# Pool's edge-gather phase: unrolled groups, head rows gathered straight into place, and a limit on gathers in flight

A Trainium2 kernel in raw Bass, reviewed for correctness before it was run.

## The reference

~~~python
import numpy as np
import jax
import jax.numpy as jnp
def _softmax(x, axis=-1):
    return jax.nn.softmax(x, axis=axis)
def _gelu(x):
    return jax.nn.gelu(x, approximate=True)
def _silu(x):
    return jax.nn.silu(x)
def _sigmoid(x):
    return jax.nn.sigmoid(x)
def _layernorm(x, axis=-1, eps=1e-05):
    m = jnp.mean(x, axis=axis, keepdims=True)
    v = jnp.var(x, axis=axis, keepdims=True)
    return (x - m) / jnp.sqrt(v + eps)
def _scatter_add(tgt, idx, src, axis=0):
    return tgt.at[idx].add(src)
def _segment_sum(src, seg, n):
    return jax.ops.segment_sum(src, seg, n)
kernel_name = 'mk_metaformer_d1_conv_nchw256_r4_77b506'
def setup_inputs(seed: int=0):
    np.random.seed(seed)
    _w = jnp.asarray
    def _rec_inputs():
        import jax
        import jax.numpy as jnp
        _gk = jax.random.key(seed)
        x = -0.0003482 + 1 * jax.random.normal(jax.random.fold_in(_gk, 1), (32, 64, 48, 48), jnp.float32)
        return x
    x = _rec_inputs()
    def _L0_conv_setup():
        import jax, jax.numpy as jnp
        import numpy as np
        GAMMA = 2
        EPS = 1e-08
        key = jax.random.key(seed)
        k1, k2 = jax.random.split(key, 2)
        B, C, H, W = (32, 64, 48, 48)
        x = jax.random.normal(k1, (B, C, H, W), jnp.float32)
        Wc = jax.random.normal(k2, (C, C), jnp.float32) * (1.0 / np.sqrt(C))
        bc = jnp.zeros((C,), jnp.float32)
        return {'x': x, 'Wc': Wc, 'bc': bc}
    _L0_conv_all = _L0_conv_setup()
    _L0_conv_in = {k: v for k, v in _L0_conv_all.items() if k in ('Wc', 'bc')}
    del _L0_conv_all
    def _L0_ffn_setup():
        import jax, jax.numpy as jnp
        import numpy as np
        B, N, D = (16, 1024, 64)
        NUM_EXPERTS, TOP_K, HEADS = (4, 2, 4)
        N_EDGES = 262144
        LN_EPS = 1e-05
        def _layernorm(x, g, b):
            mu = x.mean(-1, keepdims=True)
            var = ((x - mu) ** 2).mean(-1, keepdims=True)
            return (x - mu) * jax.lax.rsqrt(var + LN_EPS) * g + b
        def _forward(x, edge_index, W_gat, att_src, att_dst, b_gat, ln_gamma, ln_beta, W1, b1, W2, b2):
            Bc, Nc, Dc = x.shape
            M = Bc * Nc
            x_flat = x.reshape(M, Dc)
            h = (x_flat @ W_gat).reshape(M, HEADS, NUM_EXPERTS)
            loops = jnp.arange(M, dtype=edge_index.dtype)
            src = jnp.concatenate([edge_index[0], loops])
            dst = jnp.concatenate([edge_index[1], loops])
            a_src = (h * att_src).sum(-1)
            a_dst = (h * att_dst).sum(-1)
            e = jax.nn.leaky_relu(a_src[src] + a_dst[dst], negative_slope=0.2)
            e_max = jax.ops.segment_max(e, dst, num_segments=M)
            ee = jnp.exp(e - e_max[dst])
            denom = jax.ops.segment_sum(ee, dst, num_segments=M)
            alpha = ee / (denom[dst] + 1e-16)
            msg = h[src] * alpha[:, :, None]
            agg = jax.ops.segment_sum(msg, dst, num_segments=M).reshape(M, HEADS * NUM_EXPERTS) + b_gat
            scores = _layernorm(agg, ln_gamma, ln_beta).reshape(M, HEADS, NUM_EXPERTS).mean(1)
            scores = scores.reshape(Bc, Nc, NUM_EXPERTS)
            topk_s, topk_i = jax.lax.top_k(scores, TOP_K)
            w = jax.nn.softmax(topk_s, axis=-1)
            out = jnp.zeros_like(x)
            for ei in range(NUM_EXPERTS):
                g = jnp.where(topk_i == ei, w, 0.0).sum(-1)
                hh = jax.nn.gelu(x @ W1[ei] + b1[ei], approximate=False)
                out = out + g[..., None] * (hh @ W2[ei] + b2[ei])
            return out
        key = jax.random.key(seed)
        ks = jax.random.split(key, 8)
        s = 0.05
        return {'x': jax.random.normal(ks[0], (B, N, D), jnp.float32), 'W_gat': jax.random.normal(ks[1], (D, HEADS * NUM_EXPERTS), jnp.float32) * s, 'att_src': jax.random.normal(ks[2], (HEADS, NUM_EXPERTS), jnp.float32) * s, 'att_dst': jax.random.normal(ks[3], (HEADS, NUM_EXPERTS), jnp.float32) * s, 'b_gat': jnp.zeros((HEADS * NUM_EXPERTS,), jnp.float32), 'ln_gamma': jnp.ones((HEADS * NUM_EXPERTS,), jnp.float32), 'ln_beta': jnp.zeros((HEADS * NUM_EXPERTS,), jnp.float32), 'W1': jax.random.normal(ks[4], (NUM_EXPERTS, D, 2 * D), jnp.float32) * s, 'b1': jnp.zeros((NUM_EXPERTS, 2 * D), jnp.float32), 'W2': jax.random.normal(ks[5], (NUM_EXPERTS, 2 * D, D), jnp.float32) * s, 'b2': jnp.zeros((NUM_EXPERTS, D), jnp.float32), 'edge_index': jax.random.randint(ks[6], (2, N_EDGES), 0, B * N, jnp.int32)}
    _L0_ffn_all = _L0_ffn_setup()
    _L0_ffn_in = {k: v for k, v in _L0_ffn_all.items() if k in ('W_gat', 'att_src', 'att_dst', 'b_gat', 'ln_gamma', 'ln_beta', 'W1', 'b1', 'W2', 'b2', 'edge_index')}
    del _L0_ffn_all
    return {'x': x, 'L0_conv_Wc': _L0_conv_in['Wc'], 'L0_conv_bc': _L0_conv_in['bc'], 'L0_ffn_W_gat': _L0_ffn_in['W_gat'], 'L0_ffn_att_src': _L0_ffn_in['att_src'], 'L0_ffn_att_dst': _L0_ffn_in['att_dst'], 'L0_ffn_b_gat': _L0_ffn_in['b_gat'], 'L0_ffn_ln_gamma': _L0_ffn_in['ln_gamma'], 'L0_ffn_ln_beta': _L0_ffn_in['ln_beta'], 'L0_ffn_W1': _L0_ffn_in['W1'], 'L0_ffn_b1': _L0_ffn_in['b1'], 'L0_ffn_W2': _L0_ffn_in['W2'], 'L0_ffn_b2': _L0_ffn_in['b2'], 'L0_ffn_edge_index': _L0_ffn_in['edge_index']}
def reference(x, L0_conv_Wc, L0_conv_bc, L0_ffn_W_gat, L0_ffn_att_src, L0_ffn_att_dst, L0_ffn_b_gat, L0_ffn_ln_gamma, L0_ffn_ln_beta, L0_ffn_W1, L0_ffn_b1, L0_ffn_W2, L0_ffn_b2, L0_ffn_edge_index):
    import jax
    import jax.numpy as jnp
    def _L0_conv_ref(x, Wc, bc):
        import jax, jax.numpy as jnp
        import numpy as np
        GAMMA = 2
        EPS = 1e-08
        B, C, H, W = x.shape
        P = H * W
        xf = x.reshape(B, C, P)
        nrm = jnp.maximum(jnp.sqrt(jnp.sum(xf * xf, axis=1)), EPS)
        xn = xf / nrm[:, None, :]
        s = jax.nn.relu(jnp.einsum('bcp,bcq->bpq', xn, xn)) ** GAMMA
        g = jnp.einsum('oc,bcp->bop', Wc, xf) + bc[None, :, None]
        out = jnp.einsum('bpq,bcq->bcp', s, g)
        return out.reshape(B, C, H, W)
    def _L0_ffn_ref(x, W_gat, att_src, att_dst, b_gat, ln_gamma, ln_beta, W1, b1, W2, b2, edge_index):
        import jax, jax.numpy as jnp
        import numpy as np
        B, N, D = (16, 1024, 64)
        NUM_EXPERTS, TOP_K, HEADS = (4, 2, 4)
        N_EDGES = 262144
        LN_EPS = 1e-05
        def _layernorm(x, g, b):
            mu = x.mean(-1, keepdims=True)
            var = ((x - mu) ** 2).mean(-1, keepdims=True)
            return (x - mu) * jax.lax.rsqrt(var + LN_EPS) * g + b
        def _forward(x, edge_index, W_gat, att_src, att_dst, b_gat, ln_gamma, ln_beta, W1, b1, W2, b2):
            Bc, Nc, Dc = x.shape
            M = Bc * Nc
            x_flat = x.reshape(M, Dc)
            h = (x_flat @ W_gat).reshape(M, HEADS, NUM_EXPERTS)
            loops = jnp.arange(M, dtype=edge_index.dtype)
            src = jnp.concatenate([edge_index[0], loops])
            dst = jnp.concatenate([edge_index[1], loops])
            a_src = (h * att_src).sum(-1)
            a_dst = (h * att_dst).sum(-1)
            e = jax.nn.leaky_relu(a_src[src] + a_dst[dst], negative_slope=0.2)
            e_max = jax.ops.segment_max(e, dst, num_segments=M)
            ee = jnp.exp(e - e_max[dst])
            denom = jax.ops.segment_sum(ee, dst, num_segments=M)
            alpha = ee / (denom[dst] + 1e-16)
            msg = h[src] * alpha[:, :, None]
            agg = jax.ops.segment_sum(msg, dst, num_segments=M).reshape(M, HEADS * NUM_EXPERTS) + b_gat
            scores = _layernorm(agg, ln_gamma, ln_beta).reshape(M, HEADS, NUM_EXPERTS).mean(1)
            scores = scores.reshape(Bc, Nc, NUM_EXPERTS)
            topk_s, topk_i = jax.lax.top_k(scores, TOP_K)
            w = jax.nn.softmax(topk_s, axis=-1)
            out = jnp.zeros_like(x)
            for ei in range(NUM_EXPERTS):
                g = jnp.where(topk_i == ei, w, 0.0).sum(-1)
                hh = jax.nn.gelu(x @ W1[ei] + b1[ei], approximate=False)
                out = out + g[..., None] * (hh @ W2[ei] + b2[ei])
            return out
        return _forward(x, edge_index, W_gat, att_src, att_dst, b_gat, ln_gamma, ln_beta, W1, b1, W2, b2)
    def _gn(v, G=32, eps=1e-05):
        B_, C_, H_, W_ = v.shape
        g = v.reshape(B_, G, C_ // G, H_, W_)
        m = jnp.mean(g, axis=(2, 3, 4), keepdims=True)
        s = jnp.var(g, axis=(2, 3, 4), keepdims=True)
        return ((g - m) / jnp.sqrt(s + eps)).reshape(v.shape)
    def _ln_c(v, eps=1e-06):
        m = jnp.mean(v, axis=1, keepdims=True)
        s = jnp.var(v, axis=1, keepdims=True)
        return (v - m) / jnp.sqrt(s + eps)
    def _ln_t(v, eps=1e-05):
        m = jnp.mean(v, axis=-1, keepdims=True)
        s = jnp.var(v, axis=-1, keepdims=True)
        return (v - m) / jnp.sqrt(s + eps)
    def _to_tokens(v):
        B_, C_, H_, W_ = v.shape
        return v.reshape(B_, C_, H_ * W_).transpose(0, 2, 1)
    def _from_tokens(t, like):
        B_, C_, H_, W_ = like.shape
        return t.transpose(0, 2, 1).reshape(B_, C_, H_, W_)
    x = x + _L0_conv_ref(_ln_c(x), L0_conv_Wc, L0_conv_bc)
    t = _to_tokens(x)
    t = t + _L0_ffn_ref(_ln_t(t), L0_ffn_W_gat, L0_ffn_att_src, L0_ffn_att_dst, L0_ffn_b_gat, L0_ffn_ln_gamma, L0_ffn_ln_beta, L0_ffn_W1, L0_ffn_b1, L0_ffn_W2, L0_ffn_b2, L0_ffn_edge_index)
    x = _from_tokens(t, x)
    return x
_drawn_inputs = setup_inputs
def setup_inputs(seed=0):
    import zlib
    import numpy as np
    out = dict(_drawn_inputs(seed))
    spreads = {'L0_conv_bc': (0.0, 0.1),
     'L0_ffn_b_gat': (0.0, 0.8),
     'L0_ffn_ln_gamma': (1.0, 0.6),
     'L0_ffn_ln_beta': (0.0, 0.8),
     'L0_ffn_b1': (0.0, 0.8),
     'L0_ffn_b2': (0.0, 0.613)}
    factors = {'L0_ffn_W_gat': 3.747,
     'L0_ffn_att_src': 8.0,
     'L0_ffn_att_dst': 8.0,
     'L0_ffn_W1': 3.382,
     'L0_ffn_W2': 3.12}
    for name, (base, spread) in spreads.items():
        noise = np.random.default_rng([zlib.crc32(name.encode()), seed]).standard_normal(out[name].shape)
        drawn = base * np.exp(spread * noise) if base else spread * noise
        out[name] = jnp.asarray(drawn.astype(out[name].dtype))
    for name, factor in factors.items():
        out[name] = (out[name] * factor).astype(out[name].dtype)
    return out
~~~

## The kernel before

This version passed the check below.

Parts that the change does not touch are left out, as marked.

~~~python
from contextlib import ExitStack
import numpy as np
import concourse.bass as bass
import concourse.mybir as mybir
F32 = mybir.dt.float32
F16 = mybir.dt.float16
BF16 = mybir.dt.bfloat16
I32 = mybir.dt.int32
U8 = mybir.dt.uint8
ALU = mybir.AluOpType
ACT = mybir.ActivationFunctionType
AX = mybir.AxisListType
P = 128
NEG = -1.0e30
SPLIT = 64.0
GSPLIT = 4096.0
FAR = 1.0e6
def chunks(n, size=512):
    return [(o, min(size, n - o)) for o in range(0, n, size)]
class Net:
    pass
def kernel_program(nc, x, Wc, bc, Wg, att_s, att_d, b_gat, gamma, beta, W1, b1, W2, b2, edges, out):
    B, C, H, W = x.shape
    NP = H * W
    M = B * NP
    E = edges.shape[1]
    HE = Wg.shape[1]
    NH, NX = att_s.shape
    HID = W1.shape[2]
    EC = E // P
    NT = M // P
# ... lines 32 to 35 left out
    n.x2 = nc.dram_tensor("x2_d", (B, 2 * C, NP // 2), F32).ap()
    n.tn = nc.dram_tensor("tn_d", (B, 2 * C, NP // 2), F32).ap()
    n.htab = nc.dram_tensor("htab_d", (M, n.ROW), F32).ap()
    n.gidx = nc.dram_tensor("gidx_d", (E + M, 1), I32).ap()
    n.dstd = nc.dram_tensor("dst_d", (E + M, 1), I32).ap()
    n.stf = nc.dram_tensor("st_d", (E + M + 1, 1), F32).ap()
    n.xpos = nc.dram_tensor("xpos_d", (M + 1, 1), I32).ap()
    n.raw = nc.dram_tensor("raw_d", (E + M, n.ROW), F32).ap()
    n.seg = nc.dram_tensor("seg_d", (E + M, n.ROW), F32).ap()
    n.gates = nc.dram_tensor("gates_d", (2 * NX, M), F16).ap()
    n.xf = x.rearrange("b c h w -> b c (h w)")
    n.of = out.rearrange("b c h w -> b c (h w)")
    with ExitStack() as ctx:
        def sb(name, shape, dt=F32):
            return ctx.enter_context(nc.sbuf_tensor(name, shape, dt))
# ... lines 51 to 56 left out
MIRROR = 40959
PADKEY = 2.0e38
def sort_edges(nc, n, edges):
    EC, E, M = n.EC, n.E, n.M
    LOG = int(np.log2(E))
    LC = int(np.log2(EC))
    HALF = M // 2
    NR = M // EC
    BR = 64
    NBK = EC // P
    LB = 5
    LA = LOG - LC
    flat = lambda t: t[:, :, :].rearrange("p a j -> p (a j)")
    with ExitStack() as ctx:
        def sem(name):
            return ctx.enter_context(nc.semaphore(name))
        def sb(name, shape, dt=F32):
            return ctx.enter_context(nc.sbuf_tensor(name, shape, dt))
# ... lines 75 to 91 left out
        turned = ctx.enter_context(nc.psum_tensor("turned", [P, 4, 1024], F32))
# ... lines 93 to 111 left out
        TURNS = []
# ... lines 113 to 141 left out
        def _(sp):
            sp.dma_start(big[1][:, :, :].bitcast(I32), edges.rearrange("a (p j) -> p a j", p=P)).then_inc(e_in, 16)
            sp.wait_ge(p_clear, 1)
            for k in range(12):
                sp.dma_start(n.htab[k * (M // 12):(k + 1) * (M // 12), :].rearrange("(p j) c -> p (j c)", p=P), clear[:, :]).then_inc(h_clear, 16)
            sp.wait_ge(h_clear, 16 * 12)
            sp.wait_ge(v_ids, 1)
# ... lines 149 to 251 left out
        def _(dve):
            done = [0]
            def step(ins):
                done[0] += 1
                ins.then_inc(vs, 1)
                dve.wait_ge(vs, done[0])
            def pair(ap, d):
                v = ap.rearrange("p (g two run) -> p g two run", two=2, run=d)
                return v[:, :, 0, :], v[:, :, 1, :]
# ... lines 261 to 380 left out
            W = NBK * BR
# ... lines 382 to 448 left out
            step(dve.tensor_scalar(needf[:, :], needf[:, :], -12582912.0, None, ALU.add))
            step(dve.tensor_scalar(n.need[:, :], needf[:, :], 16.0, 16.0, ALU.mult, ALU.add))
            routed = 0
            def unswap(cur, nxt, mask, d):
# ... lines 453 to 498 left out
def flow(nc, n, Wc, bc, Wg, att_s, att_d, b_gat, gamma, beta, W1, b1, W2, b2):
    B, C, NP, HE, NH, NX = n.B, n.C, n.NP, n.HE, n.NH, n.NX
    RW = n.ROW
    QT = NP // P
    SL = QT // 2
    HALF = NP // 2
    CH = chunks(NP)
    NCH = len(CH)
    PAIRS = QT // 2
    STEPS = NCH * PAIRS
    LAG = 3
    SLOTS = 5
    RELS = 3
    PW = C + RW
    BATCH = [(s, min(4, SL - s)) for s in range(0, SL, 4)]
    NB = len(BATCH)
    TBATCH = [(q, min(8, QT - q)) for q in range(0, QT, 8)]
    NTB = len(TBATCH)
    E, M, NT, HID = n.E, n.M, n.NT, n.HID
    NC5 = NH * (NX + 1)
    G, W, CW = n.G, n.W, n.CW
    KCH = W // CW
    NK = G * KCH
    EARLY = 10
    TW = QT
    EW = 384
    ECH = HALF // EW
    ESTEPS = ECH * NX
    GROWS = 72
    NEXT_AT = {0: 2, 1: 3, 2: 4, 4: 5}
    NEXT_FIRST = {0: 0, 1: 1, 3: 2, 4: 3, 5: 4, 7: 5}
    AFTER_AT = {8: 0, 9: 1}
    EXP_AT, OUT_AT, SPREAD_AT = 3, 5, 10
    SPREAD_FIRST, EXP_FIRST, OUT_FIRST = 2, 6, 8
    with ExitStack() as ctx, ExitStack() as early, ExitStack() as late:
        def sb(name, shape, dt=F32):
            return ctx.enter_context(nc.sbuf_tensor(name, shape, dt))
        def sem(name):
            return ctx.enter_context(nc.semaphore(name))
        def im_sb(name, shape, dt=F32):
            return early.enter_context(nc.sbuf_tensor(name, shape, dt))
        def im_pb(name, shape):
            return early.enter_context(nc.psum_tensor(name, shape, F32))
        def ph(name, shape, dt=F32):
            return late.enter_context(nc.sbuf_tensor(name, shape, dt))
        rows = sb("rows", [P, 2, CW, RW])
        idx = sb("idx", [P, G, W], I32)
        cidx = sb("cidx", [P, 2, CW], I32)
        heads = sb("heads", [P, G], I32)
        chead = sb("chead", [P, 1], I32)
        cadh = sb("cadh", [P, RW])
        adh = sb("adh", [P, G, RW])
        pos = sb("pos", [P, NT], I32)
        nidx = sb("nidx", [P, 2, TW], I32)
        R = sb("R", [P, 2, TW, RW])
        offi = sb("offi", [P, W], I32)
        gi = sb("gi", [P, G], I32)
        pi = sb("pi", [P, 1], I32)
        fix = sb("fix", [P, G, RW])
        fixo = sb("fixo", [P, G, RW])
        fi = sb("fi", [P, 2, G], I32)
        lows = sb("lows", [P, NX, NX])
        highs = sb("highs", [P, NX, NX])
        epsg = sb("epsg", [P, 1])
        pick = sb("pick", [2 * NX, NX, HID], F16)
        pickf = sb("pickf", [2 * NX, NX, HID])
        xh = im_sb("xh", [P, 2, HALF])
        cv = im_sb("cv", [P, QT, 2 * C])
        sq = im_sb("sq", [P, QT, C])
        tk = im_sb("tk", [P, QT, C])
        tw = im_sb("tw", [P, QT, 2, C], F16)
        hl = im_sb("hl", [P, 2, NP], F16)
        lh = im_sb("lh", [P, 2, NP], F16)
        vr = im_sb("vr", [P, QT, C])
        gT = im_sb("gT", [P, 2, QT, C])
# ... lines 574 to 591 left out
        tf = im_sb("tf", [P, HALF])
        hx = im_sb("hx", [P, QT, RW])
        centre = im_sb("centre", [C, C])
        mean = im_sb("mean", [C, C])
        wcl = im_sb("wcl", [C, C])
        wcT = im_sb("wcT", [C, C])
        bcb = im_sb("bcb", [P, C])
        wgx = im_sb("wgx", [C, RW])
        adb = im_sb("adb", [C, 2, HE])
        wad = im_sb("wad", [C, 2, HE])
# ... lines 602 to 608 left out
        early.close()
        got = ph("got", [P, 2, CW, RW])
        stg = ph("stg", [P, 2, W])
        endg = ph("endg", [P, 2, W])
# ... lines 613 to 616 left out
        AD = ph("AD", [P, NH, CW + 1])
# ... lines 618 to 620 left out
        MF = ph("MF", [P, NH, CW + 1])
        X = ph("X", [P, 2, NH, CW])
        FX = ph("FX", [P, 2, NH, CW])
        G0 = ph("G0", [P, NH, NX + 1, CW + 1])
        G1 = ph("G1", [P, NH, NX + 1, CW + 1])
        S = ph("S", [P, NH, NX + 1, CW + 1])
# ... lines 627 to 652 left out
        GH = ph("GH", [P, 2, 2 * NX, TW], F16)
# ... lines 654 to 656 left out
        with ExitStack() as scan:
            tmp = lambda name, shape: scan.enter_context(nc.sbuf_tensor(name, shape, F32))
# ... lines 659 to 668 left out
            turn_ps = scan.enter_context(nc.psum_tensor("tailsT", [NC5, 3, G * P], F32))
            back_ps = scan.enter_context(nc.psum_tensor("carryT", [P, 2, G, NC5], F32))
# ... lines 671 to 673 left out
        up = [late.enter_context(nc.psum_tensor(f"up{i}", [P, 2, 512], F32)) for i in range(2)]
        gb = late.enter_context(nc.psum_tensor("gb", [P, 2, 512], F32))
        eacc = [late.enter_context(nc.psum_tensor(f"eacc{i}", [P, 512], F32)) for i in range(2)]
# ... lines 677 to 699 left out
        a_s2 = sem("a_s2")
        v_s2 = sem("v_s2")
        pe_acc = sem("pe_acc")
        v_half = sem("v_half")
        v_x2 = sem("v_x2")
        pe_post = sem("pe_post")
        a_c2 = sem("a_c2")
        v_ssq2 = sem("v_ssq2")
        a_sd2 = sem("a_sd2")
        v_rstd2 = sem("v_rstd2")
        v_t2 = sem("v_t2")
        pe_tt = sem("pe_tt")
        a_tn = sem("a_tn")
        o_x2 = [sem("o_x2_0"), sem("o_x2_1")]
        o_hx = sem("o_hx")
        o_tn = sem("o_tn")
        h_in = sem("h_in")
        i_in = sem("i_in")
        p_in = sem("p_in")
        c_rdy = sem("c_rdy")
        f_rdy = sem("f_rdy")
        pk = sem("pk")
        m_rdy = sem("m_rdy")
        ad_in = sem("ad_in")
        ad_rdy = sem("ad_rdy")
        ci_rdy = sem("ci_rdy")
        passed = sem("passed")
        sp_passed = sem("sp_passed")
        rows_in = [sem("rows_in0"), sem("rows_in1")]
        raw_out = [sem("raw_out0"), sem("raw_out1")]
        img_done = sem("img_done")
        ew_in = sem("ew_in")
        gc_in = sem("gc_in")
        g_in = [sem("g_in0"), sem("g_in1")]
        got_in = [sem("got_in0"), sem("got_in1")]
        g_free = sem("g_free")
        vq = sem("vq")
        v_exp = sem("v_exp")
        a_exp = sem("a_exp")
        v_rows = sem("v_rows")
        seg_out = [sem("seg_out0"), sem("seg_out1")]
        v_tails = sem("v_tails")
        pe_tails = sem("pe_tails")
        a_tails = sem("a_tails")
        v_car = sem("v_car")
        pe_car = sem("pe_car")
        v_carry = sem("v_carry")
        v_fi = sem("v_fi")
        fix_in = sem("fix_in")
# ... lines 749 to 771 left out
        POST_PE = {5 + 2 * i: i for i in range(NB)}
        POST_ACT = {6 + 2 * i: i for i in range(NB)}
        PRE_PE = {19 + 2 * i: i for i in range(NB)}
        PRE_ACT = {20 + 2 * i: i for i in range(NB)}
# ... lines 776 to 779 left out
        def at_least(eng, semaphore, value):
            if not isinstance(value, int) or value > 0:
                eng.wait_ge(semaphore, value)
        def pieces(c):
# ... lines 784 to 787 left out
        def walk(eng, body):
            body(0, 0, 0, False, True)
            with eng.Fori(0, B // 2 - 1) as ii:
                for k in range(2):
                    body(ii * 2 + 1 + k, 1 - k, ii + k, True, True)
            body(B - 1, 1, B // 2 - 1, True, False)
        flatrow = lambda t, o: t[o:o + G * P * W, :].rearrange("(g p j) a -> g p (j a)", p=P, j=W)
        gid, stv, env = flatrow(n.gidx, 0), flatrow(n.stf, 0), flatrow(n.stf, 1)
        segv = n.seg.rearrange("(g p j) c -> g p (j c)", p=P, j=W)
        rawv = n.raw.rearrange("(g p j) c -> g p (j c)", p=P, j=W)
        gatev = n.gates.rearrange("e (b p t) -> b p e t", p=P, t=TW)
        def chunk_of(view, g, c):
            row = view[bass.ds(g, 1), :, c * CW * RW:(c + 1) * CW * RW] if not isinstance(g, int) else view[g:g + 1, :, c * CW * RW:(c + 1) * CW * RW]
            return row.rearrange("a p x -> (a p) x")
        def one_of(view, b):
            row = view[bass.ds(b, 1)] if not isinstance(b, int) else view[b:b + 1]
            return row
        def mix(eng, body):
            body(0, 0, 0, False, 2)
            with eng.Fori(0, B // 2 - 2) as ii:
                for k in range(2):
                    body(ii * 2 + 1 + k, 1 - k, ii + k, True, 2)
            body(B - 3, 1, B // 2 - 2, True, 2)
            body(B - 2, 0, B // 2 - 1, True, 1)
            body(B - 1, 1, B // 2 - 1, True, 0)
        @block.sync
        def _(sp):
            def load(b, par):
                one = n.xf[bass.ds(b, 1), :, :].rearrange("a c x -> (a c) x") if not isinstance(b, int) else n.xf[b]
                for h in range(2):
                    sp.dma_start(xh[h * C:(h + 1) * C, par, 0:1024], one[:, h * 1024:(h + 1) * 1024]).then_inc(x_in[par], 16)
                    sp.dma_start(xh[h * C:(h + 1) * C, par, 1024:HALF], one[:, 2048 + h * P:2048 + (h + 1) * P]).then_inc(x_in[par], 16)
            def put(t, b):
                return t[bass.ds(b, 1), :, :].rearrange("a c x -> (a c) x") if not isinstance(b, int) else t[b]
            def swap_halves(par):
                sp.dma_start(lh[0:C, par, :], hl[C:P, par, :]).then_inc(l_in[par], 16)
                sp.dma_start(lh[C:P, par, :], hl[0:C, par, :]).then_inc(l_in[par], 16)
            def tokens_out(b):
                rows = n.htab[bass.ds(b * NP, NP), :] if not isinstance(b, int) else n.htab[b * NP:(b + 1) * NP, :]
                sp.wait_ge(v_t2, b + 1)
                sp.dma_start(rows.rearrange("(q p) c -> p q c", p=P), hx[:, :, :]).then_inc(o_hx, 16)
# ... lines 829 to 836 left out
            load(1, 1)
            sp.dma_start(heads[:, :], n.dstd.rearrange("(g p j) a -> p g (j a)", p=P, j=W)[:, :, 0], allow_slow_non_contiguous=True).then_inc(h_in, 16)
            sp.dma_start(idx[:, :, :], gid.rearrange("g p j -> p g j")).then_inc(i_in, 16)
            sp.dma_start(pos[:, :].rearrange("p (b t) -> p b t", t=TW), n.xpos[1:M + 1, :].rearrange("(b p t) a -> p b (t a)", p=P, t=TW)).then_inc(p_in, 16)
            sp.wait_ge(a_hl, NTB)
# ... lines 842 to 872 left out
            def load_marks(g, par):
                flat = lambda t: one_of(t, g).rearrange("a p j -> (a p) j")
                sp.dma_start(stg[:, par, :], flat(stv)).then_inc(g_in[par], 16)
                sp.dma_start(endg[:, par, :], flat(env)).then_inc(g_in[par], 16)
            def load_rows(g, c, nth):
                sp.wait_ge(raw_out[c % 2], 16 * nth)
                sp.sem_inc(sp_passed, 1)
                sp.dma_start(got[:, c % 2, :, :].rearrange("p j c -> p (j c)"), chunk_of(rawv, g, c)).then_inc(got_in[c % 2], 16)
# ... lines 881 to 887 left out
            def marks_of_group(g, par, more):
                for c in range(KCH):
                    k = g * KCH + c
                    if c < KCH - 1 or more:
                        if c or not isinstance(g, int) or g:
                            sp.wait_ge(seg_out[(c + 1) % 2], 16 * ((g * KCH + c + 1) // 2) if isinstance(g, int) else g * (8 * KCH) + 16 * ((c + 1) // 2))
                            sp.sem_inc(sp_passed, 1)
                        nc_, ng = (c + 1) % KCH, g + (c + 1) // KCH
                        load_rows(ng, nc_, ng * (KCH // 2) + nc_ // 2 + 1)
                    store_rows(g, c, k + 1)
                if more:
                    sp.wait_ge(g_free, g + 1)
                    sp.sem_inc(sp_passed, 1)
                    load_marks((g + 2) % G, par)
            marks_of_group(0, 0, True)
            with sp.Fori(0, G // 2 - 1) as it:
                for k in range(2):
                    marks_of_group(it * 2 + 1 + k, 1 - k, True)
            marks_of_group(G - 1, 1, False)
            for par in range(2):
                sp.wait_ge(g_in[par], 32 * (G // 2 + 1) - 32 * par)
# ... lines 909 to 911 left out
            def load_gates(b, par, nth):
                sp.wait_ge(g_out[par], 16 * (nth + 1))
                sp.sem_inc(sp_passed, 1)
                rows_of = n.gates[:, bass.ds(b * NP, NP)] if not isinstance(b, int) else n.gates[:, b * NP:(b + 1) * NP]
                for k in range(3):
                    halves = g[32 * k:32 * k + 2 * NX, par, :].rearrange("e (h x) -> e h x", h=2)
# ... lines 918 to 941 left out
        def _(pool):
# ... lines 943 to 949 left out
            pool.iota(gi[:, :], pattern=[[1, G]], base=0, channel_multiplier=0).then_inc(c_rdy, 1)
            pool.iota(pi[:, :], pattern=[[1, 1]], base=0, channel_multiplier=W).then_inc(c_rdy, 1)
            pool.memset(fix[:, :, :], 0.0).then_inc(f_rdy, 1)
            pool.memset(lows[:, :, :], 0.0)
            pool.memset(highs[:, :, :], 0.0).then_inc(m_rdy, 1)
            pool.memset(epsg[:, :], 1e-5)
            pool.wait_ge(m_rdy, 1)
            for i in range(NX - 1):
                pool.memset(lows[:, i + 1, 0:i + 1], 1.0)
                pool.memset(highs[:, i, i + 1:NX], 1.0).then_inc(m_rdy, 1)
            pool.memset(pickf[:, :, :], 0.0).then_inc(pk, 1)
            for k in range(2):
                pool.wait_ge(pk, k + 1)
                pool.affine_select(out=pickf[:, :, :], in_=pickf[:, :, :], compare_op=ALU.not_equal, fill=1.0 / GSPLIT,
                                   base=-k * NX, pattern=[[-1, NX], [0, HID]], channel_multiplier=1).then_inc(pk, 1)
            pool.wait_ge(pk, 3)
            pool.tensor_copy(pick[:, :, :], pickf[:, :, :]).then_inc(pk, 1)
            pool.wait_ge(p_in, 16)
            pool.tensor_scalar(pos[:, :], pos[:, :], -1.0, None, ALU.add).then_inc(m_rdy, 1)
            pool.wait_ge(h_in, 16)
            pool.wait_ge(i_in, 16)
            pool.wait_ge(f_rdy, 1)
            def gather(g, c, j0, j1):
                for j in range(j0, j1):
                    pool.indirect_dma_start(out=rows[:, c % 2, j, :], out_offset=None, in_=n.htab,
                                            in_offset=bass.IndirectOffsetOnAxis(ap=cidx[:, c % 2, j:j + 1], axis=0)).then_inc(rows_in[c % 2], 16)
            def store_raw(g, c, nth):
                pool.wait_ge(rows_in[c % 2], nth * 16 * CW)
                pool.sem_inc(passed, 1)
                pool.dma_start(chunk_of(rawv, g, c), rows[:, c % 2, :, :].rearrange("p j c -> p (j c)")).then_inc(raw_out[c % 2], 16)
            def group(g, before):
                one = (lambda t: t[:, bass.ds(g, 1)]) if before else (lambda t: t[:, g:g + 1])
                need = pool.value_load(one(n.need), min_val=16, max_val=16 * B)
                pool.wait_ge(o_hx, need)
                pool.sem_inc(passed, 1)
                pool.tensor_copy(chead[:, :], one(heads)).then_inc(ci_rdy, 1)
                pool.wait_ge(ci_rdy, g * (KCH + 1) + 1)
                pool.sem_inc(passed, 1)
                pool.indirect_dma_start(out=cadh[:, :], out_offset=None, in_=n.htab,
                                        in_offset=bass.IndirectOffsetOnAxis(ap=chead[:, 0:1], axis=0)).then_inc(ad_in, 16)
                for c in range(KCH):
                    nth = g * (KCH // 2) + c // 2
                    if before or c >= 2:
                        pool.wait_ge(raw_out[c % 2], nth * 16)
                        pool.sem_inc(passed, 1)
                    pool.tensor_copy(cidx[:, c % 2, :], one(idx)[:, :, c * CW:(c + 1) * CW].rearrange("p a j -> p (a j)")).then_inc(ci_rdy, 1)
                    pool.wait_ge(ci_rdy, g * (KCH + 1) + c + 2)
                    pool.sem_inc(passed, 1)
                    gather(g, c, 0, EARLY)
                    if c == 0:
                        pool.wait_ge(ad_in, 16 * (g + 1))
                        pool.sem_inc(passed, 1)
                        pool.tensor_copy(one(adh).rearrange("p a c -> p (a c)"), cadh[:, :]).then_inc(ad_rdy, 1)
                        pool.wait_ge(ad_rdy, g + 1)
                        pool.sem_inc(passed, 1)
                    if c:
                        store_raw(g, c - 1, g * (KCH // 2) + (c - 1) // 2 + 1)
                    elif before:
                        store_raw(g - 1, KCH - 1, g * (KCH // 2))
                    gather(g, c, EARLY, CW)
            group(0, False)
            with pool.Fori(1, G) as gg:
                group(gg, True)
            store_raw(G - 1, KCH - 1, NK // 2)
            pool.wait_ge(v_fi, 1)
            for par in range(2):
                pool.wait_ge(seg_out[par], 16 * (NK // 2))
            for k in range(G):
                pool.indirect_dma_start(out=fix[:, k, :], out_offset=None, in_=n.seg,
                                        in_offset=bass.IndirectOffsetOnAxis(ap=fi[:, 0, k:k + 1], axis=0),
                                        bounds_check=E + M - 1, oob_is_err=False).then_inc(fix_in, 16)
            pool.wait_ge(v_fixo, 1)
            for k in range(G):
                pool.indirect_dma_start(out=n.seg, out_offset=bass.IndirectOffsetOnAxis(ap=fi[:, 1, k:k + 1], axis=0),
                                        in_=fixo[:, k, :], in_offset=None,
                                        bounds_check=E + M - 1, oob_is_err=False).then_inc(fix_out, 16)
            pool.wait_ge(fix_out, 16 * G)
            with pool.Fori(0, B // 2) as it:
                for par in range(2):
                    k = it * 2 + par
                    pool.wait_ge(r_free, k + 1)
                    pool.sem_inc(passed, 1)
                    pool.tensor_copy(nidx[:, par, :], pos[:, bass.ds(k * TW, TW)]).then_inc(n_rdy, 1)
                    pool.wait_ge(n_rdy, k + 1)
                    pool.sem_inc(passed, 1)
                    for j in range(TW):
                        pool.indirect_dma_start(out=R[:, par, j, :], out_offset=None, in_=n.seg,
                                                in_offset=bass.IndirectOffsetOnAxis(ap=nidx[:, par, j:j + 1], axis=0)).then_inc(r_in[par], 16)
        @block.tensor
        def _(pe):
# ... lines 1040 to 1042 left out
            pe.wait_ge(w_ready, 2)
            pe.matmul(misc[0:C, 1, 0:C], centre[:, :], wcT[:, :], start=True, stop=True)
            pe.matmul(misc[0:C, 1, C:PW], centre[:, :], wgx[:, :], start=True, stop=True).then_inc(wct_ps, 1)
            pe.wait_ge(w_ready, 3)
            def pre(b, par, i):
# ... lines 1048 to 1052 left out
                for s in range(s0, s0 + k):
                    for h in range(2):
                        rows = slice(h * C, (h + 1) * C)
                        last = pe.matmul(misc[:, h, (s - s0) * P:(s - s0 + 1) * P], xh[rows, par, s * P:(s + 1) * P], wpre[rows, :],
                                         start=True, stop=True)
                last.then_inc(pe_pre, 1)
            def turn(b, i):
# ... lines 1060 to 1068 left out
            def post(b, par, i):
# ... lines 1070 to 1075 left out
                for s in range(s0, s0 + k):
                    for h in range(2):
                        rows = slice(h * C, (h + 1) * C)
                        last = pe.matmul(misc[:, h, (s - s0) * PW:(s - s0 + 1) * PW], x2[rows, par, s * P:(s + 1) * P], wpost[rows, :],
                                         start=True, stop=True)
                last.then_inc(pe_post, 1)
            def tokens(b, i):
# ... lines 1083 to 1108 left out
            def body(b, par, nth, before, more):
                pe.wait_ge(l_in[par], 32 * (nth + 1))
                for t in range(STEPS):
# ... lines 1112 to 1115 left out
                    for j in (0, 1):
                        pixels = slice((2 * k + j) * P, (2 * k + j + 1) * P)
                        pe.matmul(bank[:, j, 0:w], hl[:, par, pixels], hl[:, par, o:o + w], start=True, stop=False)
                        last = pe.matmul(bank[:, j, 0:w], lh[:, par, pixels], hl[:, par, o:o + w], start=False, stop=True)
                    last.then_inc(pe_gram, 1)
# ... lines 1121 to 1204 left out
        def _(act):
# ... lines 1206 to 1308 left out
            for k in range(3):
                act.wait_ge(pe_tails, k + 1)
                act.activation(rt[:, k, :], turn_ps[:, k, :], ACT.Copy).then_inc(a_tails, 1)
            act.wait_ge(v_exp, NK + 1)
            act.activation(ea[:, :, :].rearrange("c a p -> c (a p)"), ex[:, :, :].rearrange("c a p -> c (a p)"), ACT.Exp).then_inc(a_exp, 1)
            act.wait_ge(v_exp, NK + 2)
            act.activation(me[:, :, :, :].rearrange("p a g h -> p (a g h)"), mm[:, 1:3, :, :].rearrange("p a g h -> p (a g h)"), ACT.Exp).then_inc(a_exp, 1)
            act.wait_ge(m_rdy, NX)
# ... lines 1317 to 1346 left out
        def _(dve):
# ... lines 1348 to 1352 left out
            dve.wait_ge(pc, 2)
            dve.tensor_reduce(wgx[:, HE:RW], wad[:, :, :].rearrange("p a (h e) -> p (a h) e", e=NX), AX.X, ALU.add).then_inc(w_ready, 1)
            dve.wait_ge(wct_ps, 2)
            for rows in (slice(0, C), slice(C, P)):
# ... lines 1357 to 1361 left out
            CHAIN = 3
# ... lines 1363 to 1412 left out
            def norm2(b):
# ... lines 1414 to 1421 left out
                dve.tensor_tensor(hx[:, 0:16, :].rearrange("p (h s) c -> p s h c", h=2), c2[:, 0:8, :, C:PW],
                                  r[:, 0:8, :].unsqueeze(3).to_broadcast([P, 8, 2, RW]), ALU.mult)
                dve.tensor_tensor(hx[:, 16:18, :], c2[:, 8, :, C:PW], r[:, 8, :].unsqueeze(2).to_broadcast([P, 2, RW]), ALU.mult).then_inc(v_t2, 1)
            spread(0)
            scales(0)
# ... lines 1427 to 1484 left out
            dve.memset(So[:, 0:1], 0.0)
            set_up(dve.memset(S[:, :, :, CW:CW + 1], 0.0))
            dve.wait_ge(c_rdy, 3)
            dve.tensor_copy(offs[:, :], offi[:, :])
            dve.scalar_tensor_tensor(base[:, :], gi[:, :], float(P * W), pi[:, 0:1].to_broadcast([P, G]), ALU.mult, ALU.add).then_inc(c_rdy, 1)
            dve.wait_ge(c_rdy, 4)
            NL = 9
            GL = 3
            with dve.Fori(0, G // 2) as it:
                for par in range(2):
                    q = it * 2 + par
                    cnt = [0]
                    def link(ins):
                        cnt[0] += 1
                        ins.then_inc(vq, 1)
                        dve.wait_ge(vq, q * (NL * KCH + GL) + cnt[0])
                    one = lambda t: t[:, bass.ds(q, 1)]
                    dve.wait_ge(g_in[par], 32 * (it + 1))
                    for c in range(KCH):
                        k = q * KCH + c
                        st = stg[:, par, c * CW:(c + 1) * CW].unsqueeze(1).to_broadcast([P, NH, CW])
                        if c == 0:
                            dve.memset(D1[:, :, 0:1], NEG)
                            dve.memset(G1[:, :, :, 0:1], 0.0)
                            dve.wait_ge(ad_rdy, q + 1)
                            dve.tensor_copy(A1[:, :, 0:1].rearrange("p h a -> p a h"), adh[:, bass.ds(q, 1), HE + NH:HE + 2 * NH])
                        else:
                            dve.tensor_copy(D1[:, :, 0:1], MF[:, :, CW:CW + 1])
                            dve.tensor_copy(G1[:, :, :, 0:1], S[:, :, :, CW:CW + 1])
                            dve.tensor_copy(A1[:, :, 0:1], AD[:, :, CW:CW + 1])
                        dve.tensor_scalar(D0[:, :, 1:CW + 1], st, NEG, None, ALU.mult)
                        dve.tensor_scalar(A0[:, :, 1:CW + 1], st, -1.0, 1.0, ALU.mult, ALU.add)
                        dve.wait_ge(got_in[c % 2], q * (8 * KCH) + (c // 2 + 1) * 16)
                        r = got[:, c % 2, :, :]
                        link(dve.tensor_tensor(A1[:, :, 1:CW + 1], r[:, :, HE + NH:HE + 2 * NH].rearrange("p j h -> p h j"), st, ALU.mult))
                        link(dve.tensor_tensor_scan(AD[:, :, :].rearrange("p h j -> p (h j)"), A0[:, :, :].rearrange("p h j -> p (h j)"),
                                                    A1[:, :, :].rearrange("p h j -> p (h j)"), 0.0, ALU.mult, ALU.add))
                        link(dve.tensor_tensor(ee[:, :, :], r[:, :, HE:HE + NH].rearrange("p j h -> p h j"), AD[:, :, 1:CW + 1], ALU.add))
                        link(dve.scalar_tensor_tensor(D1[:, :, 1:CW + 1], ee[:, :, :], 0.2, ee[:, :, :], ALU.mult, ALU.max))
                        link(dve.tensor_tensor_scan(MF[:, :, :].rearrange("p h j -> p (h j)"), D0[:, :, :].rearrange("p h j -> p (h j)"),
                                                    D1[:, :, :].rearrange("p h j -> p (h j)"), NEG, ALU.add, ALU.max))
                        link(dve.tensor_tensor(X[:, 0, :, :], MF[:, :, 0:CW], D0[:, :, 1:CW + 1], ALU.add))
                        link(dve.tensor_tensor(X[:, 0, :, :], X[:, 0, :, :], MF[:, :, 1:CW + 1], ALU.subtract))
                        dve.tensor_tensor(X[:, 1, :, :], D1[:, :, 1:CW + 1], MF[:, :, 1:CW + 1], ALU.subtract).then_inc(v_exp, 1)
                        dve.wait_ge(a_exp, k + 1)
                        dve.tensor_copy(G0[:, :, :, 1:CW + 1], FX[:, 0, :, :].unsqueeze(2).to_broadcast([P, NH, NX + 1, CW]))
                        dve.tensor_copy(G1[:, :, NX, 1:CW + 1], FX[:, 1, :, :])
                        for h in range(NH):
                            last = dve.tensor_tensor(G1[:, h, 0:NX, 1:CW + 1], r[:, :, h * NX:(h + 1) * NX].rearrange("p j e -> p e j"),
# ... lines 1534 to 1537 left out
                        dve.tensor_copy(r[:, :, 0:NC5], S[:, :, :, :].rearrange("p h e j -> p (h e) j")[:, :, 1:CW + 1].rearrange("p c j -> p j c"))
                        dve.tensor_copy(r[:, :, NC5:RW], MF[:, :, 1:CW + 1].rearrange("p h j -> p j h")).then_inc(v_rows, 1)
                        dve.wait_ge(v_rows, k + 1)
                    dve.tensor_copy(tails[:, 0, bass.ds(q, 1), :].rearrange("p a c -> p (a c)"), S[:, :, :, CW:CW + 1].rearrange("p h e a -> p (h e a)"))
                    dve.tensor_copy(tails[:, 1, bass.ds(q, 1), :].rearrange("p a (h e) -> p (a h) e", e=NX + 1),
                                    MF[:, :, CW:CW + 1].to_broadcast([P, NH, NX + 1]))
                    dve.tensor_copy(one(heads_st), stg[:, par, 0:1])
                    dve.tensor_reduce(one(any_st), stg[:, par, :], AX.X, ALU.max)
                    link(dve.tensor_scalar(far[:, :], endg[:, par, :], -FAR, FAR, ALU.mult, ALU.add))
                    link(dve.tensor_tensor(far[:, :], far[:, :], offs[:, :], ALU.add))
                    link(dve.tensor_reduce(one(first), far[:, :], AX.X, ALU.min))
                    dve.sem_inc(g_free, 1)
                    assert cnt[0] == NL * KCH + GL, cnt
            done = [G * (NL * KCH + GL)]
            def step(ins):
                done[0] += 1
# ... lines 1554 to 1563 left out
            dve.tensor_tensor(ex[:, 1, :], rt[:, 1, :], Mo[:, 1:G * P + 1], ALU.subtract).then_inc(v_exp, 1)
            dve.wait_ge(a_exp, NK + 1)
            step(dve.tensor_tensor(ea[:, 1, :], ea[:, 1, :], rt[:, 0, :], ALU.mult))
            dve.tensor_tensor_scan(So[:, 1:G * P + 1], ea[:, 0, :], ea[:, 1, :], 0.0, ALU.mult, ALU.add).then_inc(v_car, 1)
# ... lines 1568 to 1571 left out
            mc = carry[:, 1, :, ::NX + 1]
            step(dve.tensor_tensor(mm[:, 0, :, :], fix[:, :, NC5:RW], mc, ALU.max))
            dve.tensor_tensor(mm[:, 1, :, :], fix[:, :, NC5:RW], mm[:, 0, :, :], ALU.subtract)
            dve.tensor_tensor(mm[:, 2, :, :], mc, mm[:, 0, :, :], ALU.subtract).then_inc(v_exp, 1)
            dve.tensor_copy(fixo[:, :, NC5:RW], mm[:, 0, :, :])
            dve.wait_ge(a_exp, NK + 2)
            v5 = "p g (h e) -> p g h e"
            spread5 = lambda ap: ap.unsqueeze(3).to_broadcast([P, G, NH, NX + 1])
            dve.tensor_tensor(part[:, 0, :, :].rearrange(v5, h=NH), fix[:, :, 0:NC5].rearrange(v5, h=NH), spread5(me[:, 0, :, :]), ALU.mult)
            step(dve.tensor_tensor(part[:, 1, :, :].rearrange(v5, h=NH), carry[:, 0, :, :].rearrange(v5, h=NH), spread5(me[:, 1, :, :]), ALU.mult))
# ... lines 1582 to 1584 left out
            dve.sem_inc(r_free, 2)
            bc_ = lambda k: cst[:, k, :].unsqueeze(1).to_broadcast([P, TW, HE])
            heads4 = lambda ap: ap.unsqueeze(3).to_broadcast([P, TW, NH, NX])
            v4 = lambda ap: ap.rearrange("p t (h e) -> p t h e", e=NX)
            bt = lambda ap: ap.unsqueeze(2).to_broadcast([P, TW, HE])
            b4 = lambda ap: ap.unsqueeze(2).to_broadcast([P, TW, NX])
            LINKS = [4, 4, 6, 3, 2, 5]
            LSUM = sum(LINKS)
            def gate_part(k, par, nth, p):
# ... lines 1594 to 1599 left out
                if p == 0:
# ... lines 1601 to 1606 left out
                    link(dve.tensor_tensor(T0[:, :, :], T0[:, :, :], bc_(1), ALU.add))
                elif p == 1:
                    link(dve.tensor_reduce(s1[:, :], T0[:, :, :], AX.X, ALU.add))
                    link(dve.tensor_scalar(s4[:, :], s1[:, :], 1.0 / HE, None, ALU.mult))
# ... lines 1611 to 1673 left out
_INS = ["x", "L0_conv_Wc", "L0_conv_bc", "L0_ffn_W_gat", "L0_ffn_att_src", "L0_ffn_att_dst", "L0_ffn_b_gat", "L0_ffn_ln_gamma",
        "L0_ffn_ln_beta", "L0_ffn_W1", "L0_ffn_b1", "L0_ffn_W2", "L0_ffn_b2", "L0_ffn_edge_index"]
def kernel(**inputs):
# ... lines 1677 to 1680 left out
    args = [nc.dram_tensor(k, a.shape, mybir.dt.from_np(a.dtype), kind="ExternalInput").ap() for k, a in arrays.items()]
    out = nc.dram_tensor("out_0", inputs["x"].shape, F32, kind="ExternalOutput").ap()
# ... lines 1683 to 1685 left out
~~~

## The change

The Pool engine's run over the edge groups becomes a static unrolled loop, so index columns and wait values are constants and the staging tiles `chead` and `cadh`, with their copies and semaphore, can go. The destination-head rows are gathered directly into `adh[:, g, :]`, and the Vector engine waits once for all of them through `ad_in`. Row gathers are paced by `IN_FLIGHT`, so that only about two indirect DMAs are outstanding in a chunk and the Pool queue does not fill while image DMAs are running. Chunk order, the early/late split around `EARLY` and the double buffering of `rows` and `cidx` stay as they were.

~~~diff
--- before.py
+++ after.py
@@ -519,8 +519,9 @@
     G, W, CW = n.G, n.W, n.CW
     KCH = W // CW
     NK = G * KCH
     EARLY = 10
+    IN_FLIGHT = 2
     TW = QT
     EW = 384
     ECH = HALF // EW
     ESTEPS = ECH * NX
@@ -544,10 +545,8 @@
         rows = sb("rows", [P, 2, CW, RW])
         idx = sb("idx", [P, G, W], I32)
         cidx = sb("cidx", [P, 2, CW], I32)
         heads = sb("heads", [P, G], I32)
-        chead = sb("chead", [P, 1], I32)
-        cadh = sb("cadh", [P, RW])
         adh = sb("adh", [P, G, RW])
         pos = sb("pos", [P, NT], I32)
         nidx = sb("nidx", [P, 2, TW], I32)
         R = sb("R", [P, 2, TW, RW])
@@ -720,9 +719,8 @@
         f_rdy = sem("f_rdy")
         pk = sem("pk")
         m_rdy = sem("m_rdy")
         ad_in = sem("ad_in")
-        ad_rdy = sem("ad_rdy")
         ci_rdy = sem("ci_rdy")
         passed = sem("passed")
         sp_passed = sem("sp_passed")
         rows_in = [sem("rows_in0"), sem("rows_in1")]
@@ -970,48 +968,34 @@
             pool.wait_ge(i_in, 16)
             pool.wait_ge(f_rdy, 1)
             def gather(g, c, j0, j1):
                 for j in range(j0, j1):
+                    if j >= IN_FLIGHT:
+                        pool.wait_ge(rows_in[c % 2], 16 * ((g * (KCH // 2) + c // 2) * CW + j - IN_FLIGHT + 1))
                     pool.indirect_dma_start(out=rows[:, c % 2, j, :], out_offset=None, in_=n.htab,
                                             in_offset=bass.IndirectOffsetOnAxis(ap=cidx[:, c % 2, j:j + 1], axis=0)).then_inc(rows_in[c % 2], 16)
-            def store_raw(g, c, nth):
-                pool.wait_ge(rows_in[c % 2], nth * 16 * CW)
-                pool.sem_inc(passed, 1)
+            def store_raw(g, c):
+                pool.wait_ge(rows_in[c % 2], (g * (KCH // 2) + c // 2 + 1) * 16 * CW)
                 pool.dma_start(chunk_of(rawv, g, c), rows[:, c % 2, :, :].rearrange("p j c -> p (j c)")).then_inc(raw_out[c % 2], 16)
-            def group(g, before):
-                one = (lambda t: t[:, bass.ds(g, 1)]) if before else (lambda t: t[:, g:g + 1])
-                need = pool.value_load(one(n.need), min_val=16, max_val=16 * B)
+            def group(g):
+                need = pool.value_load(n.need[0:1, g:g + 1], min_val=16, max_val=16 * B)
                 pool.wait_ge(o_hx, need)
                 pool.sem_inc(passed, 1)
-                pool.tensor_copy(chead[:, :], one(heads)).then_inc(ci_rdy, 1)
-                pool.wait_ge(ci_rdy, g * (KCH + 1) + 1)
-                pool.sem_inc(passed, 1)
-                pool.indirect_dma_start(out=cadh[:, :], out_offset=None, in_=n.htab,
-                                        in_offset=bass.IndirectOffsetOnAxis(ap=chead[:, 0:1], axis=0)).then_inc(ad_in, 16)
+                pool.indirect_dma_start(out=adh[:, g, :], out_offset=None, in_=n.htab,
+                                        in_offset=bass.IndirectOffsetOnAxis(ap=heads[:, g:g + 1], axis=0)).then_inc(ad_in, 16)
                 for c in range(KCH):
-                    nth = g * (KCH // 2) + c // 2
-                    if before or c >= 2:
-                        pool.wait_ge(raw_out[c % 2], nth * 16)
-                        pool.sem_inc(passed, 1)
-                    pool.tensor_copy(cidx[:, c % 2, :], one(idx)[:, :, c * CW:(c + 1) * CW].rearrange("p a j -> p (a j)")).then_inc(ci_rdy, 1)
-                    pool.wait_ge(ci_rdy, g * (KCH + 1) + c + 2)
-                    pool.sem_inc(passed, 1)
+                    k = g * KCH + c
+                    if k >= 2:
+                        pool.wait_ge(raw_out[c % 2], (g * (KCH // 2) + c // 2) * 16)
+                    pool.tensor_copy(cidx[:, c % 2, :], idx[:, g, c * CW:(c + 1) * CW]).then_inc(ci_rdy, 1)
+                    pool.wait_ge(ci_rdy, k + 1)
                     gather(g, c, 0, EARLY)
-                    if c == 0:
-                        pool.wait_ge(ad_in, 16 * (g + 1))
-                        pool.sem_inc(passed, 1)
-                        pool.tensor_copy(one(adh).rearrange("p a c -> p (a c)"), cadh[:, :]).then_inc(ad_rdy, 1)
-                        pool.wait_ge(ad_rdy, g + 1)
-                        pool.sem_inc(passed, 1)
-                    if c:
-                        store_raw(g, c - 1, g * (KCH // 2) + (c - 1) // 2 + 1)
-                    elif before:
-                        store_raw(g - 1, KCH - 1, g * (KCH // 2))
+                    if k:
+                        store_raw((k - 1) // KCH, (k - 1) % KCH)
                     gather(g, c, EARLY, CW)
-            group(0, False)
-            with pool.Fori(1, G) as gg:
-                group(gg, True)
-            store_raw(G - 1, KCH - 1, NK // 2)
+            for k in range(G):
+                group(k)
+            store_raw(G - 1, KCH - 1)
             pool.wait_ge(v_fi, 1)
             for par in range(2):
                 pool.wait_ge(seg_out[par], 16 * (NK // 2))
             for k in range(G):
@@ -1505,9 +1489,9 @@
                         st = stg[:, par, c * CW:(c + 1) * CW].unsqueeze(1).to_broadcast([P, NH, CW])
                         if c == 0:
                             dve.memset(D1[:, :, 0:1], NEG)
                             dve.memset(G1[:, :, :, 0:1], 0.0)
-                            dve.wait_ge(ad_rdy, q + 1)
+                            dve.wait_ge(ad_in, 16 * G)
                             dve.tensor_copy(A1[:, :, 0:1].rearrange("p h a -> p a h"), adh[:, bass.ds(q, 1), HE + NH:HE + 2 * NH])
                         else:
                             dve.tensor_copy(D1[:, :, 0:1], MF[:, :, CW:CW + 1])
                             dve.tensor_copy(G1[:, :, :, 0:1], S[:, :, :, CW:CW + 1])
~~~

## The check

The check is the build for the chip, then a run in the instruction-level simulator with its race detector on. The run must end, and the outputs must be finite and agree with the reference within bounds. The ways it can end:

A. it passes
B. a data race: two accesses to the same memory (SBUF, PSUM or DRAM) that nothing orders, a PSUM bank conflict among them
C. a semaphore race: a wait that different increments can meet, or an increment or clear that is not ordered with a wait and can change what the wait sees
D. deadlock or hang: instructions wait on each other for ever, whether the build finds the cycle, the simulator stops, or the run times out
E. NaN or inf turns up in an output or on the way
F. wrong values: finite, but they differ from the reference by more than the check allows
G. a read of memory that was never written or still holds another tile's data, or an access out of bounds
H. the build refuses the kernel: no space, an operand or instruction that the hardware rules do not allow, or a check of the builder such as low-precision accumulation
I. the chip stops the program with an error

## The review, before the run

**Pacing waits on `rows_in` (least trusted).** Before `gather` issues DMA `j` it runs `pool.wait_ge(rows_in[c % 2], 16 * ((g * (KCH // 2) + c // 2) * CW + j - IN_FLIGHT + 1))`. Take g=0, c=0.
- At j=2 the wait is for 16. DMAs 0 and 1 have both been issued, each adding 16 to the same semaphore, and nothing orders their completions.
- DMA 0 alone, DMA 1 alone, or part of each can meet the 16.
- At j=3 the wait is for 32 with 48 issued, and so on to the end of the chunk. Every paced wait asks for one DMA fewer than has been issued.

The Trainium skill's page on DMA says that a DMA's 16 counts come from engines finishing independently. It adds that two DMAs in flight on one semaphore make an intermediate value ambiguous, and that sharing a queue does not order completions.

No data hangs on these waits. Row `j` goes to its own slot, and the store waits for the full count. Values therefore cannot go wrong, but the wait is still one that different increments can meet.

The rest of the shown kernel avoids this form. `rows_in`, `raw_out`, `seg_out`, `got_in` and `r_in` are split by parity, and their shown waits ask for everything issued so far or for a chain with one DMA outstanding. The old gather waited only on the total `nth * 16 * CW`. With `IN_FLIGHT = 1` the increments would form a chain; with 2 they do not. The change passes only if the detector treats completions on Pool's queue as ordered.

**`ad_in`.** Pool no longer waits on `ad_in` between the head gathers. The Vector wait is `dve.wait_ge(ad_in, 16 * G)`, the whole total, so it is unambiguous. The writes go to disjoint `adh[:, g, :]`.

**Deadlock from that stronger wait.** Pool must reach group G-1 before Vector starts group 0.
- Pool waits on `o_hx`, `raw_out`, `rows_in` and `ci_rdy`.
- `o_hx` comes from the image phase, which Vector finishes first.
- The other three are raised by Pool's own work.
- `raw` is a full `(E + M, ROW)` DRAM tensor, so Pool needs no consumer to drain it. There is no cycle.

**`rows` reuse.** Chunk k waits `raw_out[c % 2] >= (g * (KCH // 2) + c // 2) * 16`. That is exactly the number of earlier stores of that parity, and the last of them was issued during chunk k-1. Safe.

**`raw_out` as SP sees it.** Each store of one parity is issued only after the previous one of that parity was waited for, so increments are chained. `load_rows` thresholds still match.

**`store_raw` total.** `(g * (KCH // 2) + c // 2 + 1) * 16 * CW` equals all gathers issued on that parity, and none of the next chunk on that parity has started. Safe.

**`cidx` reuse.** The `raw_out` wait implies that the gathers two chunks back have finished. `ci_rdy` now rises once per chunk, and the wait is `k + 1`. It matches.

**`heads` as index source.** It is loaded under `h_in`, which Pool waits for, and nothing shown rewrites it. The static slice has the same `[P, 1]` form as `cidx[:, c % 2, j:j + 1]`.

**`need`.** The `[0:1, g:g+1]` read takes one element. `passed` is kept after this register-valued wait. The other waits became constants, like the shown `v_fixo` wait that stands directly before an indirect DMA.

**Build limits.** `turn_ps` of `[NC5, 3, G * P]` fp32 must fit in PSUM, so G is at most 8 for the even G that divides 2624. That means at most eight `value_load` calls and 2624 unrolled row gathers. The highest `rows_in` count is 20992, the same as before. SBUF use falls.

**Numerics.** The same rows are gathered and the arithmetic is unchanged.

A 0.27, B 0.04, C 0.60, D 0.03, E 0.01, F 0.01, G 0.01, H 0.02, I 0.01

Forecast: C.

## The result

The version failed with a semaphore race.

~~~text
SemaphoreRace: Pool (I-3169) waits for semaphore $171 rows_in0 >= 16, which can be met by Pool (I-3163) (incremented it to 16) and also by Pool (I-3166) (incremented it to 32): on hardware the wait may pass after either.
~~~

## The repair

A later version passed the same check. Against the failing version:

~~~diff
--- before.py
+++ after.py
@@ -714,22 +714,23 @@
         o_tn = sem("o_tn")
         h_in = sem("h_in")
         i_in = sem("i_in")
         p_in = sem("p_in")
         c_rdy = sem("c_rdy")
         f_rdy = sem("f_rdy")
         pk = sem("pk")
         m_rdy = sem("m_rdy")
         ad_in = sem("ad_in")
+        ad_rdy = sem("ad_rdy")
         ci_rdy = sem("ci_rdy")
         passed = sem("passed")
         sp_passed = sem("sp_passed")
-        rows_in = [sem("rows_in0"), sem("rows_in1")]
+        landed = [sem(f"landed{f}") for f in range(IN_FLIGHT)]
         raw_out = [sem("raw_out0"), sem("raw_out1")]
         img_done = sem("img_done")
         ew_in = sem("ew_in")
         gc_in = sem("gc_in")
         g_in = [sem("g_in0"), sem("g_in1")]
         got_in = [sem("got_in0"), sem("got_in1")]
         g_free = sem("g_free")
         vq = sem("vq")
         v_exp = sem("v_exp")
@@ -963,38 +964,44 @@
             pool.wait_ge(pk, 3)
             pool.tensor_copy(pick[:, :, :], pickf[:, :, :]).then_inc(pk, 1)
             pool.wait_ge(p_in, 16)
             pool.tensor_scalar(pos[:, :], pos[:, :], -1.0, None, ALU.add).then_inc(m_rdy, 1)
             pool.wait_ge(h_in, 16)
             pool.wait_ge(i_in, 16)
             pool.wait_ge(f_rdy, 1)
             def gather(g, c, j0, j1):
                 for j in range(j0, j1):
-                    if j >= IN_FLIGHT:
-                        pool.wait_ge(rows_in[c % 2], 16 * ((g * (KCH // 2) + c // 2) * CW + j - IN_FLIGHT + 1))
+                    t = (g * KCH + c) * CW + j
+                    if t >= IN_FLIGHT:
+                        pool.wait_ge(landed[t % IN_FLIGHT], 16 * (t // IN_FLIGHT))
                     pool.indirect_dma_start(out=rows[:, c % 2, j, :], out_offset=None, in_=n.htab,
-                                            in_offset=bass.IndirectOffsetOnAxis(ap=cidx[:, c % 2, j:j + 1], axis=0)).then_inc(rows_in[c % 2], 16)
+                                            in_offset=bass.IndirectOffsetOnAxis(ap=cidx[:, c % 2, j:j + 1], axis=0)).then_inc(landed[t % IN_FLIGHT], 16)
             def store_raw(g, c):
-                pool.wait_ge(rows_in[c % 2], (g * (KCH // 2) + c // 2 + 1) * 16 * CW)
+                end = (g * KCH + c + 1) * CW
+                for f in range(IN_FLIGHT):
+                    pool.wait_ge(landed[f], 16 * ((end - f + IN_FLIGHT - 1) // IN_FLIGHT))
                 pool.dma_start(chunk_of(rawv, g, c), rows[:, c % 2, :, :].rearrange("p j c -> p (j c)")).then_inc(raw_out[c % 2], 16)
             def group(g):
                 need = pool.value_load(n.need[0:1, g:g + 1], min_val=16, max_val=16 * B)
                 pool.wait_ge(o_hx, need)
                 pool.sem_inc(passed, 1)
                 pool.indirect_dma_start(out=adh[:, g, :], out_offset=None, in_=n.htab,
                                         in_offset=bass.IndirectOffsetOnAxis(ap=heads[:, g:g + 1], axis=0)).then_inc(ad_in, 16)
                 for c in range(KCH):
                     k = g * KCH + c
                     if k >= 2:
                         pool.wait_ge(raw_out[c % 2], (g * (KCH // 2) + c // 2) * 16)
                     pool.tensor_copy(cidx[:, c % 2, :], idx[:, g, c * CW:(c + 1) * CW]).then_inc(ci_rdy, 1)
                     pool.wait_ge(ci_rdy, k + 1)
                     gather(g, c, 0, EARLY)
+                    if c == 0:
+                        pool.wait_ge(ad_in, 16 * (g + 1))
+                        pool.sem_inc(ad_rdy, 1)
                     if k:
                         store_raw((k - 1) // KCH, (k - 1) % KCH)
                     gather(g, c, EARLY, CW)
             for k in range(G):
                 group(k)
             store_raw(G - 1, KCH - 1)
             pool.wait_ge(v_fi, 1)
             for par in range(2):
                 pool.wait_ge(seg_out[par], 16 * (NK // 2))
@@ -1484,19 +1491,19 @@
                         dve.wait_ge(vq, q * (NL * KCH + GL) + cnt[0])
                     one = lambda t: t[:, bass.ds(q, 1)]
                     dve.wait_ge(g_in[par], 32 * (it + 1))
                     for c in range(KCH):
                         k = q * KCH + c
                         st = stg[:, par, c * CW:(c + 1) * CW].unsqueeze(1).to_broadcast([P, NH, CW])
                         if c == 0:
                             dve.memset(D1[:, :, 0:1], NEG)
                             dve.memset(G1[:, :, :, 0:1], 0.0)
-                            dve.wait_ge(ad_in, 16 * G)
+                            dve.wait_ge(ad_rdy, q + 1)
                             dve.tensor_copy(A1[:, :, 0:1].rearrange("p h a -> p a h"), adh[:, bass.ds(q, 1), HE + NH:HE + 2 * NH])
                         else:
                             dve.tensor_copy(D1[:, :, 0:1], MF[:, :, CW:CW + 1])
                             dve.tensor_copy(G1[:, :, :, 0:1], S[:, :, :, CW:CW + 1])
                             dve.tensor_copy(A1[:, :, 0:1], AD[:, :, CW:CW + 1])
                         dve.tensor_scalar(D0[:, :, 1:CW + 1], st, NEG, None, ALU.mult)
                         dve.tensor_scalar(A0[:, :, 1:CW + 1], st, -1.0, 1.0, ALU.mult, ALU.add)
                         dve.wait_ge(got_in[c % 2], q * (8 * KCH) + (c // 2 + 1) * 16)
                         r = got[:, c % 2, :, :]
~~~

## Which parts matter

Each of these was run through the same check:

- only the part of the repair at lines 723 to 723 (from `ci_rdy = sem("ci_rdy")`) of the failing version: failed with a semaphore race, as before
- the repair without its part at lines 992 to 992 (from `if k:`) of the failing version: deadlocked ("DeadlockException: Deadlock detected! / simulate(): machine quiescent with 41 timeline(s) still parked — deadlock: /   core 0 I-13943: parked on SemWait { wait: SyncWait { sync_type: semaphore, id: 196, ant_name: Some("v_fi"), wait_mode: sem_ge_imm, wait_value: Some(1), wait_reg: None }, receive_overhead_ns: 8 }")
- the repair without its part at lines 1493 to 1493 (from `dve.wait_ge(ad_in, 16 * G)`) of the failing version: passed the check

## Why

**The fault.** The new pacing wait in `gather` names a count on a semaphore that several unordered DMAs are raising:

`pool.wait_ge(rows_in[c % 2], 16 * ((g * (KCH // 2) + c // 2) * CW + j - IN_FLIGHT + 1))`

Every gather of the chunk ends in `.then_inc(rows_in[c % 2], 16)`. Only one wait in the code asks `rows_in0` for 16, namely g=0, c=0, j=2, where the value is 16 * (0 + 2 - 2 + 1).
1. The gathers j=0 and j=1 are issued with no wait, because `j >= IN_FLIGHT` is false for both.
2. Both add 16 to `rows_in0`, and nothing makes the second wait for the first.
3. Gather j=2 waits for 16. Either completion can supply it.

This is the tool's report: I-3169 waits for 16, and I-3163 and I-3166 are the two increments, seen as 16 and 32. Later trips have the same form. At gather j (2 or more) of a chunk, j gathers of that chunk have been issued on that semaphore, and the wait asks, beyond the total of the earlier chunks, for j - 1 of them.

The old kernel also had many gathers outstanding on `rows_in`, yet it passed. Its only wait asked for the whole total, `nth * 16 * CW`, which leaves no choice of increment. The intermediate threshold is what brought the race.

**What removes it.** The edits to `landed`, `gather` and `store_raw` belong together. Gather number `t = (g * KCH + c) * CW + j` increments `landed[t % IN_FLIGHT]`. Before it is issued, it waits there for `16 * (t // IN_FLIGHT)`, which is exactly what all earlier gathers of that residue add. Each semaphore then has at most one gather outstanding, so its increments form a chain and each threshold belongs to one DMA.

`store_raw` counts the gathers below `end` on each residue, `(end - f + IN_FLIGHT - 1) // IN_FLIGHT`. This is a cure: the wait now says that gather t - 2 has landed, which the old threshold did not. It also carries the limit across chunk boundaries. In the failing version j=0 and j=1 of every chunk went out unpaced, so four row gathers could be outstanding there.

**What has nothing to do with it.**
- The line that only declares `ad_rdy` (the part at 723) leaves the failure as it was.
- The Vector change from `dve.wait_ge(ad_in, 16 * G)` to `ad_rdy` is not needed. The repair without it passed, so that stronger wait neither raced nor deadlocked there.
- The Pool part that waits on `ad_in` and raises `ad_rdy` cannot be dropped while Vector waits on `ad_rdy`. Without it nothing increments `ad_rdy`. Vector stops in its first trip at `dve.wait_ge(ad_rdy, q + 1)`. Pool finishes its groups and parks later in its own stream at `pool.wait_ge(v_fi, 1)`, the wait in the message. That Vector raises `v_fi` after its loop is inferred, since that line is left out. This hang comes from splitting the pair and says nothing about the original fault.

**Not settled.** No run has the `landed` edits alone. In the passing run that kept `ad_in, 16 * G`, Pool still waited on `ad_in` once per group, which chains those increments. Keeping only the `landed` edits is the smallest part of this repair that the evidence points to (not run). The old kernel's whole-total waits over unordered gathers speak for it.

## On a chip

The values would very probably be right on a chip: each gather writes its own slot `rows[:, c % 2, j, :]`, and `store_raw` waits for the full count, so no data hangs on the paced waits. The limit would be loose, since the Trainium skill's DMA page says counts of two DMAs in flight on one semaphore mix, so the wait can pass with neither gather complete. This rests on the code and that page; no chip run is shown.

## The review in hindsight

The review was right, and the step that decided it was counting the trip j=2 at g=0, c=0: "DMA 0 alone, DMA 1 alone, or part of each can meet the 16." The tool named the same semaphore and value and two completions. Setting this wait against the old gather, which "waited only on the total", separated the new form from the accepted one.

Its closing of the deadlock over `dve.wait_ge(ad_in, 16 * G)` agrees with the run that passed with that line kept.

One point it left out: it did not look at the limit across a chunk boundary. `if j >= IN_FLIGHT` leaves the first two gathers of each chunk unpaced, and they go to the other parity's semaphore. Four row gathers can therefore be outstanding, against the two in a chunk that the change describes. This did not affect the forecast.

## What to carry to other kernels

When a change limits DMAs in flight by waiting for "all but the last n" on one semaphore, ask which completions can supply that count. With more than one outstanding, an intermediate threshold belongs to no particular DMA; a wait for everything issued on it does not have this trouble, as long as nothing more is issued on it before the wait passes. Give each in-flight slot its own semaphore, wait there for the slot's last DMA before issuing its next, so that each has at most one DMA outstanding, and number the slots across chunk boundaries. When a handshake semaphore is added, keep its increment and its wait together: with the increment removed and the wait kept, the kernel hung.
